# Edge stage: k rows for the last four edge groups fetched by indirect DMA instead of one-hot matmuls

A Trainium2 kernel in raw Bass, reviewed for correctness before it was run.

## The reference

~~~python
import numpy as np
import jax
import jax.numpy as jnp
def _softmax(x, axis=-1):
    return jax.nn.softmax(x, axis=axis)
def _gelu(x):
    return jax.nn.gelu(x, approximate=True)
def _silu(x):
    return jax.nn.silu(x)
def _sigmoid(x):
    return jax.nn.sigmoid(x)
def _layernorm(x, axis=-1, eps=1e-05):
    m = jnp.mean(x, axis=axis, keepdims=True)
    v = jnp.var(x, axis=axis, keepdims=True)
    return (x - m) / jnp.sqrt(v + eps)
def _scatter_add(tgt, idx, src, axis=0):
    return tgt.at[idx].add(src)
def _segment_sum(src, seg, n):
    return jax.ops.segment_sum(src, seg, n)
kernel_name = 'mk_sandwich_d1_jaxref_r8_13f8a5'
def setup_inputs(seed: int=0):
    np.random.seed(seed)
    _w = jnp.asarray
    def _L0_attn_setup():
        import jax, jax.numpy as jnp
        import numpy as np
        HEADS, DIM_HEAD, LANDMARKS, PINV_ITERS = (8, 64, 32, 6)
        WQK_DIM = 32
        CONV_K = 33
        def moore_penrose_pinv(x, iters):
            I = jnp.eye(x.shape[-1], dtype=x.dtype)
            abs_x = jnp.abs(x)
            scale = jnp.max(abs_x.sum(-1)) * jnp.max(abs_x.sum(-2))
            z = jnp.swapaxes(x, -1, -2) / scale
            for _ in range(iters):
                xz = x @ z
                z = 0.25 * z @ (13 * I - xz @ (15 * I - xz @ (7 * I - xz)))
            return z
        def nystrom_attention(x, qkv_w, out_w, out_b, conv_w):
            b, n, d = x.shape
            h, dh, m = (HEADS, DIM_HEAD, LANDMARKS)
            scale = dh ** (-0.5)
            qkv = x @ qkv_w
            q, k, v = jnp.split(qkv, 3, axis=-1)
            split = lambda t: t.reshape(b, n, h, dh).transpose(0, 2, 1, 3)
            q, k, v = (split(q) * scale, split(k), split(v))
            l = n // m
            q_l = q.reshape(b, h, m, l, dh).mean(axis=3)
            k_l = k.reshape(b, h, m, l, dh).mean(axis=3)
            attn1 = jax.nn.softmax(jnp.einsum('bhid,bhjd->bhij', q, k_l), axis=-1)
            attn2 = jax.nn.softmax(jnp.einsum('bhid,bhjd->bhij', q_l, k_l), axis=-1)
            attn3 = jax.nn.softmax(jnp.einsum('bhid,bhjd->bhij', q_l, k), axis=-1)
            attn2_inv = moore_penrose_pinv(attn2, PINV_ITERS)
            out = attn1 @ (attn2_inv @ (attn3 @ v))
            pad = CONV_K // 2
            res = jax.lax.conv_general_dilated(v, conv_w, window_strides=(1, 1), padding=((pad, pad), (0, 0)), dimension_numbers=('NCHW', 'OIHW', 'NCHW'), feature_group_count=h)
            out = out + res
            out = out.transpose(0, 2, 1, 3).reshape(b, n, h * dh)
            return out @ out_w + out_b
        def _reference_tuple_inner(dense, adj_rows, adj_cols, adj_vals, wq, wk, wv_w, wv_b, qkv_w, out_w, out_b, conv_w):
            b, n, d = dense.shape
            xg = nystrom_attention(dense, qkv_w, out_w, out_b, conv_w)
            enc = xg[0] + dense
            q = enc @ wq
            k = enc @ wk
            scores = jnp.einsum('bid,bjd->bij', q, k) / jnp.sqrt(jnp.float32(WQK_DIM))
            data = scores[0]
            contrib = adj_vals * data[adj_rows, adj_cols]
            A_raw = jax.ops.segment_sum(contrib, adj_rows, num_segments=n)
            alpha = jax.nn.softmax(A_raw)
            value = dense @ wv_w + wv_b
            xl = alpha[:, None] * value
            wei = jax.nn.sigmoid(-xl)
            sw = wei * wei
            xo = xl * 2 * sw + 2 * enc * (1 - sw)
            return (xo, A_raw)
        key = jax.random.key(seed)
        ks = jax.random.split(key, 12)
        n, d, E = (1024, 128, 16384)
        inner = HEADS * DIM_HEAD
        s = lambda fan: (1.0 / np.sqrt(fan)).astype(np.float32) if isinstance(fan, np.ndarray) else np.float32(1.0 / np.sqrt(fan))
        return {'dense': jax.random.normal(ks[0], (1, n, d), jnp.float32), 'adj_rows': jax.random.randint(ks[1], (E,), 0, n), 'adj_cols': jax.random.randint(ks[2], (E,), 0, n), 'adj_vals': jax.random.uniform(ks[3], (E,), jnp.float32), 'wq': jax.random.normal(ks[4], (d, WQK_DIM), jnp.float32) * s(d), 'wk': jax.random.normal(ks[5], (d, WQK_DIM), jnp.float32) * s(d), 'wv_w': jax.random.normal(ks[6], (d, d), jnp.float32) * s(d), 'wv_b': jnp.zeros((d,), jnp.float32), 'qkv_w': jax.random.normal(ks[7], (d, 3 * inner), jnp.float32) * s(d), 'out_w': jax.random.normal(ks[8], (inner, d), jnp.float32) * s(inner), 'out_b': jnp.zeros((d,), jnp.float32), 'conv_w': jax.random.normal(ks[9], (HEADS, 1, CONV_K, 1), jnp.float32) * s(CONV_K)}
    _L0_attn_in = _L0_attn_setup()
    def _L0_ffn_setup():
        import jax, jax.numpy as jnp
        import numpy as np
        B, L, D = (4, 64, 128)
        E, TOP_K = (16, 4)
        F = 4 * D
        key = jax.random.key(seed)
        ks = jax.random.split(key, 6)
        scale = 0.02
        return {'x': jax.random.normal(ks[0], (B, L, D), jnp.float32), 'keys': jax.random.normal(ks[1], (E, D), jnp.float32), 'w1': jax.random.normal(ks[2], (E, F, D), jnp.float32) * scale, 'b1': jnp.zeros((E, F), jnp.float32), 'w2': jax.random.normal(ks[3], (E, D, F), jnp.float32) * scale, 'b2': jnp.zeros((E, D), jnp.float32), 'rw': jax.random.normal(ks[4], (E, D), jnp.float32) * scale, 'rb': jnp.zeros((E,), jnp.float32)}
    _L0_ffn_in = _L0_ffn_setup()
    _d = {'L0_attn_dense': _L0_attn_in['dense'], 'L0_attn_adj_rows': _L0_attn_in['adj_rows'], 'L0_attn_adj_cols': _L0_attn_in['adj_cols'], 'L0_attn_adj_vals': _L0_attn_in['adj_vals'], 'L0_attn_wq': _L0_attn_in['wq'], 'L0_attn_wk': _L0_attn_in['wk'], 'L0_attn_wv_w': _L0_attn_in['wv_w'], 'L0_attn_wv_b': _L0_attn_in['wv_b'], 'L0_attn_qkv_w': _L0_attn_in['qkv_w'], 'L0_attn_out_w': _L0_attn_in['out_w'], 'L0_attn_out_b': _L0_attn_in['out_b'], 'L0_attn_conv_w': _L0_attn_in['conv_w'], 'L0_ffn_keys': _L0_ffn_in['keys'], 'L0_ffn_w1': _L0_ffn_in['w1'], 'L0_ffn_b1': _L0_ffn_in['b1'], 'L0_ffn_w2': _L0_ffn_in['w2'], 'L0_ffn_b2': _L0_ffn_in['b2'], 'L0_ffn_rw': _L0_ffn_in['rw'], 'L0_ffn_rb': _L0_ffn_in['rb']}
    _x0 = _d['L0_attn_dense']
    _d['L0_attn_dense'] = jax.random.normal(jax.random.fold_in(jax.random.key(seed), 1), (8, 512, 128), dtype=_x0.dtype)
    del _x0
    return _d
def reference(L0_attn_dense, L0_attn_adj_rows, L0_attn_adj_cols, L0_attn_adj_vals, L0_attn_wq, L0_attn_wk, L0_attn_wv_w, L0_attn_wv_b, L0_attn_qkv_w, L0_attn_out_w, L0_attn_out_b, L0_attn_conv_w, L0_ffn_keys, L0_ffn_w1, L0_ffn_b1, L0_ffn_w2, L0_ffn_b2, L0_ffn_rw, L0_ffn_rb):
    def _L0_attn_ref(dense, adj_rows, adj_cols, adj_vals, wq, wk, wv_w, wv_b, qkv_w, out_w, out_b, conv_w):
        import jax, jax.numpy as jnp
        import numpy as np
        HEADS, DIM_HEAD, LANDMARKS, PINV_ITERS = (8, 64, 32, 6)
        WQK_DIM = 32
        CONV_K = 33
        def moore_penrose_pinv(x, iters):
            I = jnp.eye(x.shape[-1], dtype=x.dtype)
            abs_x = jnp.abs(x)
            scale = jnp.max(abs_x.sum(-1)) * jnp.max(abs_x.sum(-2))
            z = jnp.swapaxes(x, -1, -2) / scale
            for _ in range(iters):
                xz = x @ z
                z = 0.25 * z @ (13 * I - xz @ (15 * I - xz @ (7 * I - xz)))
            return z
        def nystrom_attention(x, qkv_w, out_w, out_b, conv_w):
            b, n, d = x.shape
            h, dh, m = (HEADS, DIM_HEAD, LANDMARKS)
            scale = dh ** (-0.5)
            qkv = x @ qkv_w
            q, k, v = jnp.split(qkv, 3, axis=-1)
            split = lambda t: t.reshape(b, n, h, dh).transpose(0, 2, 1, 3)
            q, k, v = (split(q) * scale, split(k), split(v))
            l = n // m
            q_l = q.reshape(b, h, m, l, dh).mean(axis=3)
            k_l = k.reshape(b, h, m, l, dh).mean(axis=3)
            attn1 = jax.nn.softmax(jnp.einsum('bhid,bhjd->bhij', q, k_l), axis=-1)
            attn2 = jax.nn.softmax(jnp.einsum('bhid,bhjd->bhij', q_l, k_l), axis=-1)
            attn3 = jax.nn.softmax(jnp.einsum('bhid,bhjd->bhij', q_l, k), axis=-1)
            attn2_inv = moore_penrose_pinv(attn2, PINV_ITERS)
            out = attn1 @ (attn2_inv @ (attn3 @ v))
            pad = CONV_K // 2
            res = jax.lax.conv_general_dilated(v, conv_w, window_strides=(1, 1), padding=((pad, pad), (0, 0)), dimension_numbers=('NCHW', 'OIHW', 'NCHW'), feature_group_count=h)
            out = out + res
            out = out.transpose(0, 2, 1, 3).reshape(b, n, h * dh)
            return out @ out_w + out_b
        def _reference_tuple_inner(dense, adj_rows, adj_cols, adj_vals, wq, wk, wv_w, wv_b, qkv_w, out_w, out_b, conv_w):
            b, n, d = dense.shape
            xg = nystrom_attention(dense, qkv_w, out_w, out_b, conv_w)
            enc = xg[0] + dense
            q = enc @ wq
            k = enc @ wk
            scores = jnp.einsum('bid,bjd->bij', q, k) / jnp.sqrt(jnp.float32(WQK_DIM))
            data = scores[0]
            contrib = adj_vals * data[adj_rows, adj_cols]
            A_raw = jax.ops.segment_sum(contrib, adj_rows, num_segments=n)
            alpha = jax.nn.softmax(A_raw)
            value = dense @ wv_w + wv_b
            xl = alpha[:, None] * value
            wei = jax.nn.sigmoid(-xl)
            sw = wei * wei
            xo = xl * 2 * sw + 2 * enc * (1 - sw)
            return (xo, A_raw)
        return _reference_tuple_inner(dense, adj_rows, adj_cols, adj_vals, wq, wk, wv_w, wv_b, qkv_w, out_w, out_b, conv_w)[0]
    def _L0_ffn_ref(x, keys, w1, b1, w2, b2, rw, rb):
        import jax, jax.numpy as jnp
        import numpy as np
        B, L, D = (4, 64, 128)
        E, TOP_K = (16, 4)
        F = 4 * D
        diff = x[:, :, None, :] - keys
        dist2 = jnp.sum(diff * diff, axis=-1)
        logits = -dist2 + jnp.einsum('bld,ed->ble', x, rw) + rb
        topv, topi = jax.lax.top_k(logits, TOP_K)
        w = jax.nn.softmax(topv, axis=-1)
        hidden = jax.nn.gelu(jnp.einsum('bld,efd->blef', x, w1) + b1, approximate=False)
        exp_out = jnp.einsum('blef,edf->bled', hidden, w2) + b2
        sel = jnp.take_along_axis(exp_out, topi[..., None], axis=2)
        fused = jnp.sum(w[..., None] * sel, axis=2)
        return fused
    x = L0_attn_dense
    x = x + _layernorm(_L0_attn_ref(_layernorm(x, axis=-1), L0_attn_adj_rows, L0_attn_adj_cols, L0_attn_adj_vals, L0_attn_wq, L0_attn_wk, L0_attn_wv_w, L0_attn_wv_b, L0_attn_qkv_w, L0_attn_out_w, L0_attn_out_b, L0_attn_conv_w), axis=-1)
    x = x + _layernorm(_L0_ffn_ref(_layernorm(x, axis=-1), L0_ffn_keys, L0_ffn_w1, L0_ffn_b1, L0_ffn_w2, L0_ffn_b2, L0_ffn_rw, L0_ffn_rb), axis=-1)
    return x
_drawn_inputs = setup_inputs
def setup_inputs(seed=0):
    import zlib
    import numpy as np
    out = dict(_drawn_inputs(seed))
    spreads = {'L0_attn_wv_b': (0.0, 0.8),
     'L0_attn_out_b': (0.0, 0.1),
     'L0_ffn_b1': (0.0, 0.1),
     'L0_ffn_b2': (0.0, 0.1),
     'L0_ffn_rb': (0.0, 0.8)}
    factors = {'L0_attn_adj_vals': 3.797,
     'L0_attn_wq': 4.042,
     'L0_attn_wk': 4.391,
     'L0_attn_wv_w': 3.844,
     'L0_ffn_rw': 2.833}
    for name, (base, spread) in spreads.items():
        noise = np.random.default_rng([zlib.crc32(name.encode()), seed]).standard_normal(out[name].shape)
        drawn = base * np.exp(spread * noise) if base else spread * noise
        out[name] = jnp.asarray(drawn.astype(out[name].dtype))
    for name, factor in factors.items():
        out[name] = (out[name] * factor).astype(out[name].dtype)
    return out
~~~

## The kernel before

This version passed the check below.

Parts that the change does not touch are left out, as marked.

~~~python
import concourse.bass as bass
from concourse import mybir
from contextlib import ExitStack
def sandwich_kernel(nc, dense, adj_rows, adj_cols, adj_vals, wq, wk, wv_w, wv_b, qkv_w, wq_t, wk_t, out_w, out_b,
                    conv_pad, keys_t, w1_t, b1_t, w2_t, b2, rw_t, rb, out):
    fp32 = mybir.dt.float32
    bf16 = mybir.dt.bfloat16
    fp16 = mybir.dt.float16
    i32 = mybir.dt.int32
    ALU = mybir.AluOpType
    ACT = mybir.ActivationFunctionType
    AX = mybir.AxisListType
    P = 128
    B, N, D = dense.shape
    NT = N // P
    T = B * NT
    H, DH, L = 8, 64, 32
    LW = N // L
    HG = P // L
    HP = H // 2
    G2 = H // HG
    PINV = 6
    KC = 33
    HALO = KC // 2
    WIN = P + 2 * HALO
    BAND_CUTS = [min(N, H * WIN - c) for c in range(0, H * WIN, N)]
    EDGES = adj_rows.shape[0]
    EC = EDGES // P
    EG = 8
    EACT = 2
    NG = EC // EG
    QK = wq.shape[1]
    NS = 3
    E, TOPK = keys_t.shape[1], 4
    F = w1_t.shape[2]
    FC = F // P
    EPS = 1e-5
    S = 2
    TS = T // S
    JT = TS * TOPK
    NI = JT + E - 1
    JALL, IALL = S * JT, S * NI
    XW = D + 2 * E
    RING = 8
    SLOTS = 32
    YSLOTS = 44
    LEAD = 1
    GRP = 4
    XR = 24
    XSEM = 12
    WR = 4
    JB = JT // GRP
    AHEAD, LATE, KEPT = 9, 5, YSLOTS // GRP
    EB = 4
    HB = 2
    TK = NT * TOPK
    POOL_PRE = NT + 1
    ctx = ExitStack()
    with ctx:
        def sb(name, shape, dt=fp32):
            return ctx.enter_context(nc.sbuf_tensor(name, shape, dt))
        def sem(name):
            return ctx.enter_context(nc.semaphore(name))
# ... lines 64 to 88 left out
        BT = P // E
# ... lines 90 to 103 left out
        iota_r = sb("iota_r", [P, N], fp16)
        stats = sb("stats", [P, T, 6])
        mv = sb("mv", [P, T, 2])
        std = sb("std", [P, T])
        rstd = sb("rstd", [P, T])
        xlT = sb("xlT", [P, B * L])
        EDGE_OC, EDGE_OR = EDGES // 2, EDGES // 2 + NT * EG * P
        WB = F + FC
        shared = sb("shared", [P, max(EDGE_OR + EG * N, E * (WB + FC * D))])
        colb = shared[:, 0:EDGE_OC].bitcast(fp16)
        oh_c = shared[:, EDGE_OC:EDGE_OR].bitcast(bf16).rearrange("p (a c n) -> p a c n", a=2, c=NT)
        oh_r = shared[:, EDGE_OR:EDGE_OR + EG * N].bitcast(bf16).rearrange("p (a j n) -> p a j n", a=2, j=EG)
        EDGE_OR1 = EDGE_OR + EG * N // 2
        qlT, klT = [shared[:, EDGE_OR1 + i * HP * B * L:EDGE_OR1 + (i + 1) * HP * B * L]
                    .rearrange("p (c n) -> p c n", c=HP) for i in range(2)]
        p1 = xnT[:, 2 * N:4 * N].rearrange("p (a j) -> p a j", j=L)
        p3 = xnT[:, 4 * N:6 * N].rearrange("p (g n) -> p g n", g=G2)
        p3T = xnT[:, 6 * N:8 * N].rearrange("p (g t n) -> p g t n", g=G2, t=NT)
        band_up = shared[:, EDGE_OC:EDGE_OC + H * WIN].rearrange("p (h m) -> p h m", h=H)
        outT = shared[:, EDGE_OR1:EDGE_OR1 + NT * N].rearrange("p (c n) -> p c n", c=NT)
        w2_sb = shared[:, E * WB:E * (WB + FC * D)].rearrange("p (e c d) -> p e c d", e=E, c=FC)
        BH = B // S
        XL = 2 * BH * D
        xl = [m[:, a:a + n * XL // 2].rearrange("p (a b d) -> p a b d", a=n, b=BH)
              for m, a, n in ((xnT, 0, 2), (shared, WR * WB, NT))]
        sg = [m[:, a:a + 2 * XL].rearrange("p (a b d) -> p a b d", a=NT, b=BH)
              for m, a in ((xnT, XL), (shared, WR * WB + 2 * XL))]
        TE = TS * E
# ... lines 132 to 149 left out
        xgb = att[:, 4, :].rearrange("p (t d) -> p t d", t=NT)
        encT = att[:, 5, :]
        q_tok = att[:, 6, 0:NT * QK].rearrange("p (t q) -> p t q", t=NT)
        araw = sb("araw", [P, NT])
        kf = sb("kf", [P, NT, QK])
        kres = sb("kres", [P, NT, QK])
        ksp = sb("ksp", [P, NT, NS, QK], bf16)
        idx_i = sb("idx_i", [P, 2, EC], i32)
        idx_f = sb("idx_f", [P, 2, EC])
        neg = sb("neg", [P, EC])
        vals = sb("vals", [P, EC])
        colT = sb("colT", [P, EC], fp16)
        col_dram = nc.dram_tensor("col_dram", [EDGES], fp16, kind="Internal").ap()
        kv, kvr = [xnT[:, i * N:(i + 1) * N].rearrange("p (a j q) -> p a j q", a=2, j=EG) for i in range(2)]
        kvs = xnT[:, 2 * N:2 * N + EG * NS * QK].bitcast(bf16).rearrange("p (a j n q) -> p a j n q", a=2, j=EG, n=NS)
        prod = xnT[:, 4 * N:4 * N + NT * NS * QK].rearrange("p (t n q) -> p t n q", t=NT, n=NS)
        row_away = xnT[:, 6 * N:7 * N].bitcast(fp16).rearrange("p (a n) -> p a n", n=N)
        asc = sb("asc", [P, 4])
        aexp = sb("aexp", [P, NT])
        alpha = sb("alpha", [P, NT])
        nalpha = sb("nalpha", [P, NT])
        shift = sb("shift", [P, T])
        nmr = sb("nmr", [P, T])
        attf = att[:, :, :].rearrange("p a n -> p (a n)")
        taken = [0]
# ... lines 175 to 180 left out
        top8 = of_att(TS * 8).rearrange("p (t k) -> p t k", t=TS)
        topi = of_att(TS * 8).bitcast(mybir.dt.uint32).rearrange("p (t k) -> p t k", t=TS)
        chosen_b = of_att(TE // 2).bitcast(bf16).rearrange("p (t e) -> p t e", t=TS)
        pos, lane, tile_of, pos_i, lane_i = [of_att(TS * TOPK).rearrange("p (t k) -> p t k", t=TS) for _ in range(5)]
# ... lines 185 to 187 left out
        YW = 2 * D
# ... lines 189 to 206 left out
        xd = [nc.dram_tensor(f"xd{h}", [P * TS, XW], fp32, kind="Internal").ap() for h in range(S)]
        yd = nc.dram_tensor("yd", [TOPK * P * T, D], fp32, kind="Internal").ap()
# ... lines 209 to 211 left out
        HOT = TOPK * P // 2
# ... lines 213 to 236 left out
        w1b = nc.dram_tensor("w1b", [P, E, WB], fp32, kind="Internal").ap()
# ... lines 238 to 240 left out
        YCHUNKS = TS * D // YW
        yk = shared[:, 0:TOPK * TS * D].rearrange("p (k n) -> p k n", k=TOPK)
        YCUTS = [b * NT for b in range(BH + 1)]
        Y_PE = (1, 3)
# ... lines 245 to 247 left out
        bank = [ctx.enter_context(nc.psum_tensor(f"bank{i}", [P, 512], fp32)) for i in range(8)]
# ... lines 249 to 273 left out
        ohc_ready, ohr_ready, kg_ps, kv_ready, kvu_ready, kvr_ready, kvs_ready, g_done = [sem(s) for s in (
            "ohc_ready", "ohr_ready", "kg_ps", "kv_ready", "kvu_ready", "kvr_ready", "kvs_ready",
            "g_done")]
        alpha_ps, arow_ready, aexp_ready = [sem(s) for s in ("alpha_ps", "arow_ready", "aexp_ready")]
# ... lines 278 to 287 left out
        gT_ps, gT_ready, own_ready = sem("gT_ps"), sem("gT_ready"), sem("own_ready")
        xg_in, y_out = [[sem(f"{s}{i}") for i in range(n)] for s, n in (("xg_in", XSEM), ("y_out", RING))]
        xgT_ps, xgT_ready, up_ps, h_ready, down_ps, y_ready = [sem(s) for s in (
            "xgT_ps", "xgT_ready", "up_ps", "h_ready", "down_ps", "y_ready")]
        w1_in = [sem(f"w1_in{s}") for s in range(WR)]
        yk_in, pool_done = [sem(f"yk_in{i}") for i in range(3 + len(YCUTS) - 1)], sem("pool_done")
        out_ready, out_done = sem("out_ready"), sem("out_done")
        block = ctx.enter_context(nc.Block())
        def tok(t):
            return slice(t * P, (t + 1) * P)
        def loaded(b):
            return min(b, 2 + b // 4)
        def freed(eng, sem, count):
            if count > 0:
                eng.wait_ge(sem, count)
        def step_of(n):
            return n // JT * NI + n % JT
        def tile_at(i):
            return i // NI * JT + min(i % NI, JT - 1)
        def brought(i):
            if i < NI:
                return min(JT, tile_at(i) + 2 + min(i, LEAD)) + min(max(0, i - NI + 3 + LEAD), 2 + LEAD)
            return min(JALL, tile_at(i) + 2 + LEAD)
        def hots_of(i):
            j = i - HOT_STEP
            return TS + j if 0 <= j < TS else None
        HOT_STEP, LIST_STEP = 44, 69
        def x2T_bank(b):
            return bank[b % 2] if b < BH else bank[5]
        def bias_bank(q):
            return bank[2 + 4 * (q % 2)] if q < 4 else bank[4]
        def of_steps(eng, row, i, most):
            at = i // NI * P + i % NI
            _, r = nc.values_load_multi_w_load_instructions(
                row[0:1, at:at + min(EB, NI - i % NI)], engines=[eng.engine], min_val=0, max_val=most,
                skip_runtime_bounds_check_because="the experts are clamped to 0..E-1 when the row is made, "
                                                  "the slots are taken modulo SLOTS or YSLOTS")
            return list(r)
# ... lines 326 to 333 left out
        def owns(eng, i):
            return of_steps(eng, own_row, i, YSLOTS * 2 * E - 1)
        def over_b(ap, t):
            return ap[:, :, :].rearrange("p (b t) d -> p t b d", t=NT)[:, t, :, :]
        def over_part(ap, t, h):
            return over_b(ap, t)[:, h * BH:(h + 1) * BH, :]
        def tiles(h):
# ... lines 341 to 355 left out
        def _(sp):
# ... lines 357 to 360 left out
            sp.dma_start(wvb_row[:, :], wv_b.rearrange("(a d) -> a d", a=1).broadcast_to([P, D])).then_inc(wv_in, 16)
            sp.dma_start(band_up[:, :, :], bass.AP(tensor=conv_pad.tensor, offset=0,
                                                   ap=[[1, P], [conv_pad.shape[1], H], [1, WIN]])).then_inc(band_in, 16)
            sp.dma_start(idx_i[:, 0, :], adj_rows.rearrange("(p c) -> p c", p=P)).then_inc(edge_in, 16)
            sp.dma_start(idx_i[:, 1, :], adj_cols.rearrange("(p c) -> p c", p=P)).then_inc(edge_in, 16)
            sp.dma_start(vals[:, :], adj_vals.rearrange("(p c) -> p c", p=P)).then_inc(edge_in, 16)
            sp.dma_start(wqkv_sb[:, :], qkv_w).then_inc(wqkv_in, 16)
            for w_sb, w in ((wqT_sb, wq_t), (wkT_sb, wk_t)):
# ... lines 369 to 376 left out
            sp.dma_start(rwT[:, :], rw_t).then_inc(ffnc_in, 16)
            sp.dma_start(rb_row[:, :], rb.rearrange("(a d) -> a d", a=1).broadcast_to([P, E])).then_inc(ffnc_in, 16)
            sp.dma_start(w1b[:, :, 0:F], w1_t).then_inc(w_in, 16)
            sp.dma_start(w1b[:, :, F:WB], b1_t).then_inc(w_in, 16)
            sp.wait_ge(colT_ready, 1)
            sp.dma_start(col_dram.rearrange("(c e) -> c e", e=P), colT[:, :]).then_inc(col_moved, 16)
            sp.wait_ge(col_moved, 16)
            sp.dma_start(colb[:, :], col_dram.rearrange("(a e) -> a e", a=1).broadcast_to([P, EDGES]))\
              .then_inc(col_moved, 16)
            sp.wait_ge(const_ready, 2)
            for i in range(BT):
                sp.dma_start(b2_bd[i * E:(i + 1) * E, i * D:(i + 1) * D], b2).then_inc(ffnc_in, 16)
            sp.wait_ge(alpha_ps, 1)
            sp.dma_start(w2_sb, w2_t).then_inc(w_in, 16)
            def store_rows(h):
                sp.wait_ge(xn_ready, B + (h + 1) * BH)
                sp.wait_ge(gates_ready, 2 * h + 2)
                sp.dma_start(xd[h].rearrange("(p t) w -> p (t w)", p=P),
                             xrow[:, :, :].rearrange("p t w -> p (t w)")).then_inc(xd_done, 16)
            def result(b):
                sp.wait_ge(out_ready, b + 1)
                sp.dma_start(out[b, :, :].rearrange("(t p) d -> p t d", p=P), x[:, b * NT:(b + 1) * NT, :])\
                  .then_inc(out_done, 16)
            def first_weights(i, e):
                freed(sp, h_ready, i - WR + 1)
                sp.dma_start(w1_now[:, i % WR, :], w1b[:, bass.ds(e, 1), :].rearrange("p a f -> p (a f)"))\
                  .then_inc(w1_in[i % WR], 16)
            def finish(i):
# ... lines 405 to 412 left out
                      .then_inc(yk_at(0, c)[0], 16)
                elif j >= 44 and j % 4 == 0 and (j - 44) // 4 < BH:
                    result((j - 44) // 4)
            store_rows(0)
            sp.wait_ge(w_in, 48)
            sp.wait_ge(exp_ready, 1)
            for i in range(IALL):
                if i == NI:
                    sp.wait_ge(exp_ready, 3)
                if first_of_group(i):
                    group = experts(sp, i)
                if i == 2:
                    sp.wait_ge(xg_in[1], 16)
                first_weights(i, group[i % NI % EB])
                if i == HOT_STEP + 12:
                    store_rows(1)
                elif i >= NI:
                    finish(i)
            for s in range(RING):
                sp.wait_ge(y_out[s], 16 * JALL // RING)
            for c, (t, e) in enumerate(zip(YCUTS, YCUTS[1:])):
                sp.dma_start(yk[:, :, t * D:e * D], stored(1)[:, :, t * D:e * D]).then_inc(yk_at(1, c)[0], 16)
            for b in range(BH, B):
                result(b)
            sp.wait_ge(out_done, 16 * B)
        @block.gpsimd
        def _(pool):
# ... lines 440 to 475 left out
                               pattern=[[1, P]], channel_multiplier=-1)
            pool.memset(ones_b[:, :], 1.0)
            def iota(out, pattern, base, mult):
                return pool.iota(out, pattern=pattern, base=base, channel_multiplier=mult,
                                 allow_small_or_imprecise_dtypes=True)
            iota(code[:, :], [[0, S], [1, TS]], 0, TS)
            iota(ncode[:, :], [[0, S], [-1, TS]], 0, -TS)
            iota(row_of[:, :], [[P * TS, S], [1, TS]], 0, TS)
            iota(place[:, :], [[P, JT]], 0, 1)
            iota(iota_p[:, :], [[0, 1]], 0, 1).then_inc(const_ready, 1)
            pool.wait_ge(xg_ps, 1)
            iota(iota_x, [[1, P], [0, TK]], 0, 0).then_inc(const_ready, 1)
            pool.wait_ge(enc_ready, 1)
            for t in range(NT):
                if t == 0:
                    pool.wait_ge(gated_done, NT)
                elif t == 1:
                    pool.wait_ge(x2_ready, BH)
                elif t == NT - 1:
                    pool.wait_ge(gated_done, NT + 1)
                pool.wait_ge(sw_ready, NT + t + 1)
                step(pool.tensor_tensor(out=xl[1][:, t, :, :], in0=xl[1][:, t, :, :], in1=over_part(xn, t, 1),
                                        op=ALU.subtract))
                step(pool.tensor_tensor(out=xl[1][:, t, :, :], in0=xl[1][:, t, :, :], in1=sg[1][:, t, :, :],
                                        op=ALU.mult))
# ... lines 501 to 510 left out
            step(pool.tensor_tensor(out=xrow[:, :, D + E:XW], in0=part_of[1][:, :, :], in1=part_of[3][:, :, :], op=ALU.add))
            pool.wait_ge(gsum_ready, 1)
            pool.tensor_tensor(out=xrow[:, :, D:D + E], in0=gates[:, :, :],
                               in1=gsum[:, tiles(0)].unsqueeze(2).broadcast_to([P, TS, E]), op=ALU.mult)\
                .then_inc(gates_ready, 1)
            pool.tensor_tensor(out=gates[:, :, :], in0=gates[:, :, :],
                               in1=gsum[:, tiles(0)].unsqueeze(2).broadcast_to([P, TS, E]), op=ALU.mult)\
                .then_inc(gates_ready, 1)
            def rows(n):
                if n >= XR:
                    pool.wait_ge(own_ready, 3 * ((n - XR) // GRP) + 1)
                if n >= XSEM:
                    pool.wait_ge(xg_in[n % XSEM], 16 * (n // XSEM))
                pool.indirect_dma_start(out=xg[:, n % XR, :], out_offset=None, in_=xd[n // JT][:, :],
                                        in_offset=bass.IndirectOffsetOnAxis(ap=idx_src[:, n:n + 1], axis=0))\
                    .then_inc(xg_in[n % XSEM], 16)
            def results(m):
                pool.wait_ge(y_ready, step_of(m) + E)
                if m >= RING:
                    pool.wait_ge(y_out[m % RING], 16 * (m // RING))
                pool.indirect_dma_start(out=yd[:, :],
                                        out_offset=bass.IndirectOffsetOnAxis(ap=idx_dst[:, m:m + 1], axis=0),
                                        in_=yg[:, m % YSLOTS, :], in_offset=None).then_inc(y_out[m % RING], 16)
            pool.wait_ge(pool_done, POOL_PRE)
            pool.wait_ge(idx_ready, 1)
            pool.wait_ge(xd_done, 16)
            def gathers(b):
                for n in range(b * GRP, (b + 1) * GRP):
                    rows(n)
            def scatters(b):
                for m in range(b * GRP, (b + 1) * GRP):
# ... lines 542 to 563 left out
        def _(act):
# ... lines 565 to 657 left out
            act.activation(q_tok[:, :, :].rearrange("p t q -> p (t q)"), bank[2][:, 0:NT * QK], ACT.Copy,
                           scale=QK ** -0.5).then_inc(q_ready, 1)
            def split_1(pair, s):
                act.wait_ge(kv_ready, 2 * pair + s + 3)
                act.activation(kvs[:, s, :, 0, :], kv[:, s, :, :], ACT.Copy).then_inc(kvu_ready, 1)
            def split_2(pair, s):
                act.wait_ge(kvr_ready, 2 * pair + s + 1)
# ... lines 665 to 691 left out
            split_2(NG // 2 - 1, 0)
            act.wait_ge(g_done, NG)
            last_rows(NG // 2 - 1, 1)
            split_1(NG // 2 - 1, 1)
# ... lines 696 to 820 left out
        def _(dve):
# ... lines 822 to 874 left out
            values(1)
            batch_norm(6)
            values(2)
            batch_norm(7)
            xnT_copy(5)
            values(3)
            dve.wait_ge(edge_in, 48)
            step(v.tensor_copy(idx_f[:, :, :], idx_i[:, :, :]))
            step(v.tensor_scalar(neg[:, :], idx_f[:, 1, :], 0.0, float(N), ALU.is_lt, ALU.mult))
            step(v.tensor_tensor(out=idx_f[:, 1, :], in0=idx_f[:, 1, :], in1=neg[:, :], op=ALU.add))
            v.tensor_scalar(idx_f[:, 1, :], idx_f[:, 1, :], 0.0, float(N - 1), ALU.max, ALU.min)\
             .then_inc(colT_need, 1)
            values(4)
            dve.wait_ge(xl_ps, 1)
            v.tensor_copy(xlT[:, :], bank[7][:, 0:B * L]).then_inc(xl_ready, 1)
            xnT_copy(7)
            values(5)
            dve.wait_ge(const_ready, 2)
            for c in range(2):
                dve.wait_ge(kl_ps, c + 1)
                v.tensor_scalar(klT[:, 2 * c:2 * c + 2, :].rearrange("p c n -> p (c n)"), bank[6 + c][:, :],
                                1.0 / LW, None, ALU.mult).then_inc(kl_ready, 1)
            def shift_max(ps, dst, mx, out_sem):
                step(v.tensor_reduce(out=mx, in_=ps, axis=AX.X, op=ALU.max))
                v.tensor_tensor(out=dst, in0=ps, in1=mx.unsqueeze(2).broadcast_to(list(dst.shape)),
                                op=ALU.subtract).then_inc(out_sem, 1)
            def normalise_rows(p, s):
                step(v.tensor_reduce(out=s, in_=p, axis=AX.X, op=ALU.add))
                step(v.reciprocal(s, s))
                return v.tensor_tensor(out=p, in0=p, in1=s.unsqueeze(2).broadcast_to(list(p.shape)), op=ALU.mult)
# ... lines 905 to 907 left out
            for o in range(2):
                ins = v.tensor_scalar(of_pair(r1, o), bank[6 + o][:, 0:HP * L].rearrange("p (c l) -> p c l", l=L),
                                      DH ** -0.5, None, ALU.mult)
            ins.then_inc(r1_ready, 1)
            values(6)
# ... lines 913 to 921 left out
            step(v.tensor_reduce(out=a2s[:, :], in_=a2[:, :, :], axis=AX.X, op=ALU.add))
            v.tensor_reduce(out=mx2[:, 0:1], in_=a2s[:, :], axis=AX.X, op=ALU.max).then_inc(max_ready, 1)
            dve.wait_ge(xT_ps, 1)
            v.tensor_reduce(out=mx2[:, 1:2], in_=bank[0][:, :], axis=AX.X, op=ALU.max).then_inc(max_ready, 1)
            p3_max(0)
            dve.wait_ge(max_ps, 1)
# ... lines 928 to 930 left out
            step(v.reciprocal(sinv[:, 2:3], sinv[:, 2:3]))
            v.tensor_scalar(z[:, :, :], xT[:, :, :], sinv[:, 2:3], None, ALU.mult).then_inc(z_ready, 1)
            v.tensor_scalar(zT[:, :, :], a2[:, 0:G2, :], sinv[:, 2:3], None, ALU.mult).then_inc(zT_ready, 1)
            p3_max(1)
            def p1_max(h):
# ... lines 936 to 1030 left out
            dve.wait_ge(encT_k_q_ps, 2)
            step(v.tensor_copy(kf[:, :, :].rearrange("p c q -> p (c q)"), bank[3][:, 0:NT * QK]))
            step(v.tensor_copy(ksp[:, :, 0, :], kf[:, :, :]))
            step(v.tensor_tensor(out=kres[:, :, :], in0=kf[:, :, :], in1=ksp[:, :, 0, :], op=ALU.subtract))
            step(v.tensor_copy(ksp[:, :, 1, :], kres[:, :, :]))
            v.tensor_tensor(out=ksp[:, :, 2, :], in0=kres[:, :, :], in1=ksp[:, :, 1, :], op=ALU.subtract)\
             .then_inc(ksp_ready, 1)
            def one_hot_cols(pair, s):
                g = 2 * pair + s
                dve.wait_ge(kg_ps, 2 * pair + s + 1)
                for c in range(NT):
                    ins = v.tensor_scalar(oh_c[:, s, c, :], colb[:, bass.ds(g * (EG * P), EG * P)],
                                          iota_c[:, c:c + 1], None, ALU.is_equal)
                ins.then_inc(ohc_ready, 1)
            def one_hot_rows(pair, s):
                g = 2 * pair + s
                dve.wait_ge(g_done, 2 * pair + s + 1)
                for j in range(EG - EACT):
                    ins = v.tensor_scalar(oh_r[:, s, j, :], iota_r[:, :], idx_f[:, 0, bass.ds(g * EG + j, 1)], None,
                                          ALU.is_equal)
                ins.then_inc(ohr_ready, 1)
            def product(pair, s):
                g = 2 * pair + s
                dve.wait_ge(kg_ps, 2 * pair + s + 3)
                v.tensor_tensor(out=kv[:, s, :, :],
                                in0=bank[s][:, 0:EG * QK].rearrange("p (j q) -> p j q", j=EG),
                                in1=vals[:, bass.ds(g * EG, EG)].unsqueeze(2).broadcast_to([P, EG, QK]),
                                op=ALU.mult).then_inc(kv_ready, 1)
            def middle(pair, s):
                dve.wait_ge(kvu_ready, 2 * (2 * pair + s) + 1)
                v.tensor_tensor(out=kvr[:, s, :, :], in0=kv[:, s, :, :], in1=kvs[:, s, :, 0, :], op=ALU.subtract)\
                 .then_inc(kvr_ready, 1)
            def lower(pair, s):
                dve.wait_ge(kvu_ready, 2 * (2 * pair + s) + 2)
                v.tensor_tensor(out=kvs[:, s, :, 2, :], in0=kvr[:, s, :, :], in1=kvs[:, s, :, 1, :],
                                op=ALU.subtract).then_inc(kvs_ready, 1)
            def group(pair, s, left=2):
                product(pair, s)
                if left > 1:
                    one_hot_cols(pair + 1, s)
                middle(pair, s)
                if left > 0:
                    one_hot_rows(pair + (s + 1) // 2, (s + 1) % 2)
                lower(pair, s)
            dve.sem_inc(kv_ready, 2)
            with dve.Fori(0, NG // 2 - 1) as pair:
                group(pair, 0)
                group(pair, 1)
            group(NG // 2 - 1, 0, 1)
            group(NG // 2 - 1, 1, 0)
            enc(BH)
            enc(BH + 1)
            dve.wait_ge(alpha_ps, 1)
            dve.wait_ge(q_ready, 1)
            step(v.tensor_tensor(out=prod[:, :, :, :], in0=bank[4][:, 0:NT * NS * QK]
                                 .rearrange("p (t n q) -> p t n q", t=NT, n=NS),
                                 in1=q_tok[:, :, :].unsqueeze(2).broadcast_to([P, NT, NS, QK]), op=ALU.mult))
            step(v.tensor_reduce(out=araw[:, :], in_=prod[:, :, :, :].rearrange("p t n q -> p t (n q)"), axis=AX.X,
                                 op=ALU.add))
            v.tensor_reduce(out=asc[:, 0:1], in_=araw[:, :], axis=AX.X, op=ALU.max).then_inc(arow_ready, 1)
            dve.wait_ge(alpha_ps, 2)
            v.tensor_reduce(out=asc[0:1, 2:3], in_=bank[5][0:1, 0:P], axis=AX.X, op=ALU.max, negate=True)\
             .then_inc(arow_ready, 1)
            dve.wait_ge(alpha_ps, 3)
# ... lines 1095 to 1098 left out
            v.tensor_scalar(nalpha[:, :], aexp[:, :], asc[:, 0:1], -1.0, ALU.mult, ALU.mult).then_inc(alpha_ready, 1)
            v.tensor_scalar(alpha[:, :], aexp[:, :], asc[:, 0:1], None, ALU.mult).then_inc(alpha_ready, 1)
            enc(BH + 3).then_inc(enc_ready, 1)
            dve.wait_ge(alpha_ready, 2)
# ... lines 1103 to 1158 left out
            def norm_2(h):
# ... lines 1160 to 1163 left out
                dve.wait_ge(norm_ready, B + h + 1)
            def per_tile(ap, h):
                return ap[:, tiles(h)].unsqueeze(2).broadcast_to([P, TS, E])
            def per_expert(ap):
                return ap[:, :].unsqueeze(1).broadcast_to([P, TS, E])
            def logits_1(h):
# ... lines 1170 to 1268 left out
            def expert_row(h):
# ... lines 1270 to 1279 left out
                v.scalar_tensor_tensor(out=own_row[:, of], in0=y_row[:, of], scalar=float(2 * E), in1=made,
                                       op0=ALU.mult, op1=ALU.add).then_inc(exp_ready, 1)
            def first_hots(g, at, hots, n):
                v.tensor_tensor(out=hots[:, g, :, :], in0=iota_x[:, 0:n, :],
                                in1=at[:, g * TK:(g + 1) * TK].unsqueeze(1).broadcast_to([P, n, TK]),
# ... lines 1285 to 1454 left out
            def bring(g):
# ... lines 1456 to 1467 left out
                v.tensor_reduce(out=idx_dst[:, n:n + GRP], in_=own[:, s:s + GRP, E:2 * E], axis=AX.X, op=ALU.max)\
                 .then_inc(own_ready, 1)
            def y_add(i, at, own_at):
                dve.wait_ge(down_ps, i + 1)
                dve.wait_ge(own_ready, 3 * (tile_at(i) // GRP + 1))
# ... lines 1473 to 1539 left out
        def _(pe):
            mm = nc.tensor.matmul
            def transposes(dst, src, n, width=P):
                for t in range(n):
                    ins = nc.tensor.transpose(dst(t), src(t), ident[:, :])
                return ins
            def idle(n, at):
                for _ in range(n):
                    mm(bank[at][:, :], zeros[:, 0:P], zeros[:, :], start=True, stop=True)
# ... lines 1549 to 1598 left out
            value_product(B - 2)
            pe.wait_ge(colT_need, 1)
            pe.wait_ge(*xnT_of(B - 1))
            nc.tensor.transpose(bank[1][:, 0:P], idx_f[:, 1, :], ident[:, :]).then_inc(colT_ps, 1)
            def head(ap, h, cols=slice(None)):
                return ap[h % 2 * DH:(h % 2 + 1) * DH, h // 2, cols]
            pe.wait_ge(ql_ready, 2)
# ... lines 1606 to 1691 left out
            def beside(i, n):
# ... lines 1693 to 1716 left out
                else:
                    p1_T(i - 4)
            def by_head(done, out, at, lhsT, rhs, start=True, stop=True, width=L):
                for g in range(G2):
                    for h in range(HG):
# ... lines 1722 to 1769 left out
            for t in range(NT):
                ins = mm(bank[2][:, t * QK:(t + 1) * QK], encT[:, tok(t)], wq_sb[:, :], start=True, stop=True)
            ins.then_inc(encT_k_q_ps, 1)
            pe.sem_inc(kg_ps, 2)
            pe.sem_inc(g_done, 2)
            pe.wait_ge(ksp_ready, 1)
            mm(bank[4][:, 0:NT * NS * QK], zeros[:, 0:P], zeros[:, 0:NT * NS * QK], start=True, stop=False,
               skip_group_check=True)
            def gather(pair, s):
                pe.wait_ge(ohc_ready, 2 * pair + s + 1)
                pe.wait_ge(kv_ready, 2 * pair + s + 1)
                for j in range(EG):
                    for c in range(NT):
                        for n in range(NS):
                            ins = mm(bank[s][:, j * QK:(j + 1) * QK], oh_c[:, s, c, j * P:(j + 1) * P],
                                     ksp[:, c, n, :], start=(c == 0 and n == 0), stop=(c == NT - 1 and n == NS - 1))
                ins.then_inc(kg_ps, 1)
            def segment(pair, s):
                pe.wait_ge(ohr_ready, 2 * pair + s + 1)
                pe.wait_ge(ohr_act, 4 * pair + 2 * s + 2)
                pe.wait_ge(kvs_ready, 2 * pair + s + 1)
                for j in range(EG):
                    for c in range(NT):
                        ins = mm(bank[4][:, c * NS * QK:(c + 1) * NS * QK], oh_r[:, s, j, tok(c)],
                                 kvs[:, s, j, :, :].rearrange("p n q -> p (n q)"), start=False, stop=False,
                                 skip_group_check=True)
                ins.then_inc(g_done, 1)
            gather(0, 0)
            with pe.Fori(0, NG // 2 - 1) as pair:
                gather(pair, 1)
                segment(pair, 0)
                gather(pair + 1, 0)
                segment(pair, 1)
            gather(NG // 2 - 1, 1)
            segment(NG // 2 - 1, 0)
            segment(NG // 2 - 1, 1)
            mm(bank[4][:, 0:NT * NS * QK], zeros[:, 0:P], zeros[:, 0:NT * NS * QK], start=False, stop=True,
               skip_group_check=True).then_inc(alpha_ps, 1)
            idle(3, 7)
            pe.wait_ge(arow_ready, 1)
            mm(bank[5][0:1, 0:P], asc[:, 0:1], ident[:, :], start=True, stop=True).then_inc(alpha_ps, 1)
            pe.wait_ge(arow_ready, 2)
            mm(bank[6][:, 0:1], ones[0:1, :], asc[0:1, 2:3], start=True, stop=True).then_inc(alpha_ps, 1)
            pe.wait_ge(aexp_ready, 1)
            mm(bank[5][:, P:P + 1], ones[:, :], asc[:, 1:2], start=True, stop=True).then_inc(alpha_ps, 1)
            pe.wait_ge(comb_ready, 1)
            mm(bank[5][:, 0:E], ones[:, :], ksq[:, :], start=True, stop=True)
            mm(bank[5][:, E:2 * E], ones[:, :], comb[:, :], start=True, stop=True).then_inc(ksq_ps, 1)
# ... lines 1818 to 1822 left out
            def router(b):
# ... lines 1824 to 1826 left out
                for t in range(NT):
                    at = (b % BH * NT + t) * E
                    ins = mm(bank[4][:, at:at + E], xT_ring[:, b % 2, tok(t)], comb[:, :], start=True, stop=True)
                if b % BH == BH - 1:
                    ins.then_inc(logit_ps, 1)
# ... lines 1832 to 1836 left out
            def table(t):
                pe.wait_ge(hot_lane_ready, t + 1)
                pe.wait_ge(hot_ready, 2 * (t // NT) + 2 if t < TS else 2 * BH + 2 * (t - TS + 1))
                for k in range(TOPK):
                    g, c = t // NT, t % NT * TOPK + k
# ... lines 1842 to 1853 left out
            def bias_rows(q):
                pe.wait_ge(gT_ready, max(q, 1) if q < 4 else q + 2)
                mm(bias_bank(q)[:, :], gT[:, q % 4 // 2, :], b2_bd[:, (q % 2) * 512:(q % 2 + 1) * 512],
                   start=True, stop=True).then_inc(gT_ps, 1)
# ... lines 1858 to 1884 left out
                    prefix(1)
                elif i == HOT_STEP + 16:
                    step_experts(1)
                if hots_of(i - 1):
                    table(hots_of(i - 1))
            def finish(i):
                j = i - NI
                if j == 1:
                    gates_T(1)
                elif j in (4, 6, 8, 10):
                    bias_rows(4 + (j - 4) // 2)
            def rows_T(n):
                pe.wait_ge(xg_in[n % XSEM], 16 * (n // XSEM + 1))
                freed(pe, xgT_ready, n - 1)
                nc.tensor.transpose(bank[n % 2][:, 0:P], xg[:, n % XR, 0:D], ident[:, :]).then_inc(xgT_ps, 1)
            def up(i, at):
                pe.wait_ge(xgT_ready, tile_at(i) + 1)
                pe.wait_ge(w1_in[i % WR], 16 * (i // WR + 1))
                freed(pe, h_ready, i - 1)
                x_now = xgT[:, bass.ds(at, 1), :].rearrange("p a d -> p (a d)")
                for c in range(FC):
                    ins = mm(bank[2 + i % 2][:, tok(c)], w1_now[:, i % WR, tok(c)], x_now, start=True, stop=True)
                ins.then_inc(up_ps, 1)
            def down(i, e):
                pe.wait_ge(h_ready, i + 1)
                freed(pe, y_ready, i - 1)
                for c in range(FC):
                    ins = mm(bank[6 + i % 2][:, 0:D], hT[:, i % 2, tok(c)], w2_sb[:, bass.ds(e, 1), c, :]
                             .rearrange("p a d -> p (a d)"), start=(c == 0), stop=(c == FC - 1))
                ins.then_inc(down_ps, 1)
# ... lines 1915 to 1952 left out
def kernel(**inputs):
# ... lines 1954 to 1957 left out
    E, F, D = a["w1"].shape
    P, DH = 128, 64
    H = a["qkv_w"].shape[1] // (3 * DH)
    taps = a["conv_w"].reshape(H, -1)
    K = taps.shape[1]
# ... lines 1963 to 1974 left out
    args = {k: nc.dram_tensor(f"in_{k}", v.shape, mybir.dt.from_np(v.dtype), kind="ExternalInput").ap()
            for k, v in arrays.items()}
    args["out"] = nc.dram_tensor("out_x", a["dense"].shape, mybir.dt.float32, kind="ExternalOutput").ap()
# ... lines 1978 to 1981 left out
~~~

## The change

The edge stage gathers a row of k for every edge with one-hot matmuls, group by group. This version writes k to DRAM once and lets the otherwise idle GpSimd queue fetch the rows of the last four of the sixteen groups by indirect DMA while the first twelve still go through TensorE. VectorE then multiplies the fetched rows by the edge values directly, so those groups need no column one-hots and no gather matmuls, and the tail of the three-way split is reordered to overlap. The fetches borrow four of the existing `xg_in` semaphores, and a helper `landed` accounts for the offset in later waits.

~~~diff
--- before.py
+++ after.py
@@ -28,8 +28,10 @@
     EC = EDGES // P
     EG = 8
     EACT = 2
     NG = EC // EG
+    GP = 4
+    PP = (NG - GP) // 2
     QK = wq.shape[1]
     NS = 3
     E, TOPK = keys_t.shape[1], 4
     F = w1_t.shape[2]
@@ -112,8 +114,9 @@
         shared = sb("shared", [P, max(EDGE_OR + EG * N, E * (WB + FC * D))])
         colb = shared[:, 0:EDGE_OC].bitcast(fp16)
         oh_c = shared[:, EDGE_OC:EDGE_OR].bitcast(bf16).rearrange("p (a c n) -> p a c n", a=2, c=NT)
         oh_r = shared[:, EDGE_OR:EDGE_OR + EG * N].bitcast(bf16).rearrange("p (a j n) -> p a j n", a=2, j=EG)
+        kgp = early[:, 0:GP * EG * QK].rearrange("p (a j q) -> p a j q", a=GP, j=EG)
         EDGE_OR1 = EDGE_OR + EG * N // 2
         qlT, klT = [shared[:, EDGE_OR1 + i * HP * B * L:EDGE_OR1 + (i + 1) * HP * B * L]
                     .rearrange("p (c n) -> p c n", c=HP) for i in range(2)]
         p1 = xnT[:, 2 * N:4 * N].rearrange("p (a j) -> p a j", j=L)
@@ -158,8 +161,9 @@
         idx_f = sb("idx_f", [P, 2, EC])
         neg = sb("neg", [P, EC])
         vals = sb("vals", [P, EC])
         colT = sb("colT", [P, EC], fp16)
+        k_dram = nc.dram_tensor("k_dram", [N, QK], fp32, kind="Internal").ap()
         col_dram = nc.dram_tensor("col_dram", [EDGES], fp16, kind="Internal").ap()
         kv, kvr = [xnT[:, i * N:(i + 1) * N].rearrange("p (a j q) -> p a j q", a=2, j=EG) for i in range(2)]
         kvs = xnT[:, 2 * N:2 * N + EG * NS * QK].bitcast(bf16).rearrange("p (a j n q) -> p a j n q", a=2, j=EG, n=NS)
         prod = xnT[:, 4 * N:4 * N + NT * NS * QK].rearrange("p (t n q) -> p t n q", t=NT, n=NS)
@@ -299,8 +303,10 @@
             return min(b, 2 + b // 4)
         def freed(eng, sem, count):
             if count > 0:
                 eng.wait_ge(sem, count)
+        def landed(n):
+            return xg_in[n % XSEM], 16 * (n // XSEM + 1) + (16 * EG if n % XSEM < GP else 0)
         def step_of(n):
             return n // JT * NI + n % JT
         def tile_at(i):
             return i // NI * JT + min(i % NI, JT - 1)
@@ -385,8 +391,10 @@
               .then_inc(col_moved, 16)
             sp.wait_ge(const_ready, 2)
             for i in range(BT):
                 sp.dma_start(b2_bd[i * E:(i + 1) * E, i * D:(i + 1) * D], b2).then_inc(ffnc_in, 16)
+            sp.wait_ge(ksp_ready, 1)
+            sp.dma_start(k_dram.rearrange("(c p) q -> p c q", p=P), kf[:, :, :]).then_inc(edge_in, 16)
             sp.wait_ge(alpha_ps, 1)
             sp.dma_start(w2_sb, w2_t).then_inc(w_in, 16)
             def store_rows(h):
                 sp.wait_ge(xn_ready, B + (h + 1) * BH)
@@ -421,9 +429,9 @@
                     sp.wait_ge(exp_ready, 3)
                 if first_of_group(i):
                     group = experts(sp, i)
                 if i == 2:
-                    sp.wait_ge(xg_in[1], 16)
+                    sp.wait_ge(*landed(1))
                 first_weights(i, group[i % NI % EB])
                 if i == HOT_STEP + 12:
                     store_rows(1)
                 elif i >= NI:
@@ -484,8 +492,17 @@
             iota(place[:, :], [[P, JT]], 0, 1)
             iota(iota_p[:, :], [[0, 1]], 0, 1).then_inc(const_ready, 1)
             pool.wait_ge(xg_ps, 1)
             iota(iota_x, [[1, P], [0, TK]], 0, 0).then_inc(const_ready, 1)
+            pool.wait_ge(colT_need, 2)
+            pool.wait_ge(edge_in, 64)
+            for a in range(GP):
+                for j in range(EG):
+                    at = (NG - GP + a) * EG + j
+                    pool.indirect_dma_start(out=kgp[:, a, j, :], out_offset=None, in_=k_dram[:, :],
+                                            in_offset=bass.IndirectOffsetOnAxis(
+                                                ap=idx_i[:, 1, at:at + 1].bitcast(mybir.dt.uint32), axis=0))\
+                        .then_inc(xg_in[a], 16)
             pool.wait_ge(enc_ready, 1)
             for t in range(NT):
                 if t == 0:
                     pool.wait_ge(gated_done, NT)
@@ -519,9 +536,9 @@
             def rows(n):
                 if n >= XR:
                     pool.wait_ge(own_ready, 3 * ((n - XR) // GRP) + 1)
                 if n >= XSEM:
-                    pool.wait_ge(xg_in[n % XSEM], 16 * (n // XSEM))
+                    pool.wait_ge(*landed(n - XSEM))
                 pool.indirect_dma_start(out=xg[:, n % XR, :], out_offset=None, in_=xd[n // JT][:, :],
                                         in_offset=bass.IndirectOffsetOnAxis(ap=idx_src[:, n:n + 1], axis=0))\
                     .then_inc(xg_in[n % XSEM], 16)
             def results(m):
@@ -883,8 +900,10 @@
             step(v.tensor_scalar(neg[:, :], idx_f[:, 1, :], 0.0, float(N), ALU.is_lt, ALU.mult))
             step(v.tensor_tensor(out=idx_f[:, 1, :], in0=idx_f[:, 1, :], in1=neg[:, :], op=ALU.add))
             v.tensor_scalar(idx_f[:, 1, :], idx_f[:, 1, :], 0.0, float(N - 1), ALU.max, ALU.min)\
              .then_inc(colT_need, 1)
+            dve.wait_ge(colT_need, 1)
+            v.tensor_copy(idx_i[:, 1, :], idx_f[:, 1, :]).then_inc(colT_need, 1)
             values(4)
             dve.wait_ge(xl_ps, 1)
             v.tensor_copy(xlT[:, :], bank[7][:, 0:B * L]).then_inc(xl_ready, 1)
             xnT_copy(7)
@@ -1048,13 +1067,17 @@
                 for j in range(EG - EACT):
                     ins = v.tensor_scalar(oh_r[:, s, j, :], iota_r[:, :], idx_f[:, 0, bass.ds(g * EG + j, 1)], None,
                                           ALU.is_equal)
                 ins.then_inc(ohr_ready, 1)
-            def product(pair, s):
+            def product(pair, s, fetched=None):
                 g = 2 * pair + s
-                dve.wait_ge(kg_ps, 2 * pair + s + 3)
-                v.tensor_tensor(out=kv[:, s, :, :],
-                                in0=bank[s][:, 0:EG * QK].rearrange("p (j q) -> p j q", j=EG),
+                if fetched is None:
+                    dve.wait_ge(kg_ps, 2 * pair + s + 3)
+                    rows = bank[s][:, 0:EG * QK].rearrange("p (j q) -> p j q", j=EG)
+                else:
+                    dve.wait_ge(xg_in[fetched], 16 * EG)
+                    rows = kgp[:, fetched, :, :]
+                v.tensor_tensor(out=kv[:, s, :, :], in0=rows,
                                 in1=vals[:, bass.ds(g * EG, EG)].unsqueeze(2).broadcast_to([P, EG, QK]),
                                 op=ALU.mult).then_inc(kv_ready, 1)
             def middle(pair, s):
                 dve.wait_ge(kvu_ready, 2 * (2 * pair + s) + 1)
@@ -1072,13 +1095,20 @@
                 if left > 0:
                     one_hot_rows(pair + (s + 1) // 2, (s + 1) % 2)
                 lower(pair, s)
             dve.sem_inc(kv_ready, 2)
-            with dve.Fori(0, NG // 2 - 1) as pair:
+            with dve.Fori(0, PP - 1) as pair:
                 group(pair, 0)
                 group(pair, 1)
-            group(NG // 2 - 1, 0, 1)
-            group(NG // 2 - 1, 1, 0)
+            group(PP - 1, 0, 1)
+            product(PP - 1, 1)
+            middle(PP - 1, 1)
+            for a in range(GP):
+                product(PP + a // 2, a % 2, a)
+                lower(PP - 1 + (a + 1) // 2, (a + 1) % 2)
+                one_hot_rows(PP + a // 2, a % 2)
+                middle(PP + a // 2, a % 2)
+            lower(NG // 2 - 1, 1)
             enc(BH)
             enc(BH + 1)
             dve.wait_ge(alpha_ps, 1)
             dve.wait_ge(q_ready, 1)
@@ -1794,16 +1824,16 @@
                                  kvs[:, s, j, :, :].rearrange("p n q -> p (n q)"), start=False, stop=False,
                                  skip_group_check=True)
                 ins.then_inc(g_done, 1)
             gather(0, 0)
-            with pe.Fori(0, NG // 2 - 1) as pair:
+            with pe.Fori(0, PP - 1) as pair:
                 gather(pair, 1)
                 segment(pair, 0)
                 gather(pair + 1, 0)
                 segment(pair, 1)
-            gather(NG // 2 - 1, 1)
-            segment(NG // 2 - 1, 0)
-            segment(NG // 2 - 1, 1)
+            gather(PP - 1, 1)
+            for a in range(NG - 2 * PP + 2):
+                segment(PP - 1 + a // 2, a % 2)
             mm(bank[4][:, 0:NT * NS * QK], zeros[:, 0:P], zeros[:, 0:NT * NS * QK], start=False, stop=True,
                skip_group_check=True).then_inc(alpha_ps, 1)
             idle(3, 7)
             pe.wait_ge(arow_ready, 1)
@@ -1893,9 +1923,9 @@
                     gates_T(1)
                 elif j in (4, 6, 8, 10):
                     bias_rows(4 + (j - 4) // 2)
             def rows_T(n):
-                pe.wait_ge(xg_in[n % XSEM], 16 * (n // XSEM + 1))
+                pe.wait_ge(*landed(n))
                 freed(pe, xgT_ready, n - 1)
                 nc.tensor.transpose(bank[n % 2][:, 0:P], xg[:, n % XR, 0:D], ident[:, :]).then_inc(xgT_ps, 1)
             def up(i, at):
                 pe.wait_ge(xgT_ready, tile_at(i) + 1)
~~~

## The check

The check is the build for the chip, then a run in the instruction-level simulator with its race detector on. The run must end, and the outputs must be finite and agree with the reference within bounds. The ways it can end:

A. it passes
B. a data race: two accesses to the same memory (SBUF, PSUM or DRAM) that nothing orders, a PSUM bank conflict among them
C. a semaphore race: a wait that different increments can meet, or an increment or clear that is not ordered with a wait and can change what the wait sees
D. deadlock or hang: instructions wait on each other for ever, whether the build finds the cycle, the simulator stops, or the run times out
E. NaN or inf turns up in an output or on the way
F. wrong values: finite, but they differ from the reference by more than the check allows
G. a read of memory that was never written or still holds another tile's data, or an access out of bounds
H. the build refuses the kernel: no space, an operand or instruction that the hardware rules do not allow, or a check of the builder such as low-precision accumulation
I. the chip stops the program with an error

## The review, before the run

Numbers used: N=512, EC=128, EG=8, NG=16, GP=4, PP=6, QK=32, XSEM=12.

**Fetch path.** `kf[p,c]` holds token c*128+p, and the store through `"(c p) q -> p c q"` puts it in that row of `k_dram`. The store waits for `ksp_ready`, which follows the stepped write of `kf`. Pool waits for `edge_in` 64, which is 48 from the loads plus 16 from the store. The store is issued only after VectorE has passed its wait for 48, so its increment cannot satisfy that wait early. The indices are the clamped ones: `v.tensor_copy(idx_i[:, 1, :], idx_f[:, 1, :])` runs after a wait on `colT_need` 1, and Pool waits for 2. They lie in 0..511, inside `k_dram`. Column `at=(NG-GP+a)*EG+j` matches the `vals` slice and the chunk order of the old one-hots. The 32 fetches write all of `kgp`.

**xg_in reuse.** Each of `xg_in[0..3]` gets eight increments of 16. The product waits for the full 128, so no partial sum can pass. Later gathers start only after `enc_ready`, when VectorE has consumed all four groups. `landed(n)` adds 128 exactly where n%12<4. `landed(n-XSEM)` gives the old 16*(n//XSEM) plus that offset. SP's wait becomes 144. `bring` is not fully shown. The `xg` slots are recycled on `own_ready` alone, and that must also cover PE's transposes, so `bring` very probably waits on PE's transposes and not on `xg_in`.

**Group counts.** PE runs gather 0, then 1..10 in five trips, then 11. It runs segments 0..9 in the loop and six more, 10..15. VectorE's products 0..9 are in the loop, then 10, 11 and the fetched 12..15. Row one-hots reach 10 in the loop, then 11, then 12..15. Column one-hots stop at 11. `lower` runs 11..14 inside the last loop and 15 after it. Each `ohr_ready`, `kvs_ready` and `g_done` wait therefore finds its count.

**Order lost with the gathers.** Old products also implied, through PE order, that segment g-2 was over.
- `kv`: product 13 overwrites slot 1 after middle 11. `lower` 11, which lies between them, waits for `kvu_ready` 24, and that follows middle 11. The same holds for 14 and 15.
- `kvr`: middle 12 follows `one_hot_rows` 12, which waits for `g_done` 13. That means segment 10, which waited for `lower` 10.
- `kvs`: ACT's visible tail waits for `g_done` NG before `last_rows` and `split_1` of group 15. That is segment 13, so the slot is free without the gather. The hidden ACT loop should have the same form, since the old product never covered its row writes.

**Deadlock.** `lower` 11 needs split 2 of 11, which needs middle 11, already issued. Rows 12 need segment 10, which needs only `lower` 10, rows 10 and ACT's rows. Later trips repeat this. Pool and SP block only on things before the edge loop; SP's new wait precedes its older and later wait on `alpha_ps`.

**PSUM.** Banks 0 and 1 are guarded by `kv_ready` and `kg_ps` as before. Bank 4 keeps its opening and closing zero matmuls.

**Numerics and build.** Fetched k is plain fp32, where the old path summed three bf16 parts. Shapes agree, [P,8,32] on both sides. Thirty-two small fetches are outstanding at once, well inside the descriptor space as the Trainium skill's DMA page describes the rings.

**Least trusted place.** `kgp = early[:, 0:GP*EG*QK]` takes 1024 words of a buffer whose other tenants are not shown. `iota_x`, written by Pool just before and needed later, must lie elsewhere, and so must anything PE reads between the k and q products, such as `wq_sb`. Earlier attention readers are ordered: k depends on them or they precede it in PE order. Later writers are ordered too: ACT passes `kv_ready` 18, SP passes `alpha_ps`, and Pool passes `enc_ready`. An overlap with a live tenant would give a race or wrong values. Nothing visible indicates one.

Chances: A 0.70, B 0.11, C 0.04, D 0.04, E 0.01, F 0.04, G 0.02, H 0.03, I 0.01.
Forecast: A

## The result

The version passed the check. It also gave the right result on a Trainium2 chip.

## Which parts matter

Each of these was run through the same check:

- the change without its part at lines 389 to 488 (from `sp.wait_ge(alpha_ps, 1)`) of the kernel before: deadlocked ("DeadlockException: Deadlock detected! / simulate(): machine quiescent with 53 timeline(s) still parked — deadlock: /   core 0 I-11110: parked on DeviceAcquire { device: Engine { engine: PE, component: WAIT_STAGE }, role: OTHER, parts: DeviceParts { mask: 65535, mode: 0 } }")
- the change without its part at lines 523 to 887 (from `pool.wait_ge(xg_in[n % XSEM], 16 * (n // XSEM))`) of the kernel before: deadlocked ("DeadlockException: Deadlock detected! / simulate(): machine quiescent with 53 timeline(s) still parked — deadlock: /   core 0 I-11208: parked on DeviceAcquire { device: Engine { engine: PE, component: WAIT_STAGE }, role: OTHER, parts: DeviceParts { mask: 65535, mode: 0 } }")
- the change without its part at lines 1052 to 1080 (from `def product(pair, s):`) of the kernel before: deadlocked ("DeadlockException: Deadlock detected! / simulate(): machine quiescent with 41 timeline(s) still parked — deadlock: /   core 0 I-11193: parked on DeviceAcquire { device: Engine { engine: PE, component: WAIT_STAGE }, role: OTHER, parts: DeviceParts { mask: 65535, mode: 0 } }")

## Why

**The fetched rows arrive before they are read.** Pool issues eight indirect DMAs per group, each ending in `.then_inc(xg_in[a], 16)`. VectorE waits `dve.wait_ge(xg_in[fetched], 16 * EG)`, which is 128 and so all eight. Each group has its own semaphore, so no other group's increment can stand in for a missing one. The Trainium skill's DMA page says that only the full count means all data has landed. A wait of 16 could pass with rows missing (not run).

**By the code nothing else feeds that wait, and two runs fit.** Without the part at lines 389 to 488, the store of k and the fetches are gone. In code order VectorE reaches product 12 having issued middle 11 but not `lower` 11. It waits there for 128 on `xg_in[0]`. The only other increment comes from `rows`, behind `pool.wait_ge(enc_ready, 1)`, and VectorE gives `enc_ready` after the edge stage. By the code PE then stops at segment 11, wanting `kvs_ready` 12.

Without the part at lines 523 to 887, the index copy and its second `colT_need` increment are gone. Pool stops at `pool.wait_ge(colT_need, 2)`, before any fetch, and the same chain follows. Both messages, as printed, show an instruction parked on acquiring PE's wait stage; they name no semaphore.

**Source and indices.** `sp.wait_ge(ksp_ready, 1)` puts the store after `kf` is written. VectorE passes `dve.wait_ge(edge_in, 48)` earlier in its code than it gives `ksp_ready`. So the store's 16 can only be the last step to Pool's `edge_in` 64. `idx_i` holds the wrapped and clamped columns, 0 to 511.

**Both engines switch at group 12.** PE gathers 0 to 11: group 0 first, 1 to 10 in five loop trips, then 11. With the initial 2, `kg_ps` ends at 14. The run without lines 1052 to 1080 restored the old VectorE loop. Its product 12 waits for `kg_ps` 15, which PE never gives. There `lower` 11 and rows 12 are already issued, so by the code PE gets as far as segment 12, which needs `kvs_ready` 13. The segments still number 16: ten in the loop, then `NG - 2 * PP + 2` = 6.

**Slot reuse without the gather wait.** The old product of group g also implied that segment g-2 was over. `lower` g-2 now protects `kv` and `kvr` where ACT reads them: it waits for `kvu_ready` 2(g-2)+2, so ACT has done both splits of g-2. In VectorE order `lower` 10 precedes product 12 and middle 12, `lower` 11 precedes product 13, and so on. Moving `lower` 11 and `lower` 12 behind `one_hot_rows` 13 would be a deadlock by the code: rows 13 need segment 11, and segment 11 waits for `kvs_ready` 12 (not run). For `kvs`, ACT's printed tail waits for `g_done` NG, which is segment 13, before `split_1` of group 15.

**The borrowed semaphores.** `landed(n)` adds 128 where n % 12 < 4. With the old value, `rows_T(0)` would wait for 16, which the fetches have already met, and could read `xg` before its gather lands (not run).

**Not settled.** Each run removed several lines together. None isolates the `landed` offsets, the `idx_i` copy apart from its increment, or the PE loop bounds. That `early` is free during the edge stage, and that ACT's omitted loop guards `kvs`, rests on the clean pass under the race detector.

## On a chip

The version also gave the right result on a Trainium2 chip, so correctness there rests on that shown run. How it would behave over many runs with other DMA timing is shown by nothing here. The ordering of the fetches rests on waits for full completion counts in the code, which is what the skill's DMA page asks for.

## The review in hindsight

The forecast was right. The deciding steps were the group counts ("gather 0, then 1..10 in five trips, then 11", with VectorE's products 12 to 15 taken from the fetched rows) and the paragraph on order lost with the gathers. One left-out run supports the first: with VectorE's old loop restored beside PE's new one, the kernel deadlocked. The reverse was not run.

For `kvr` the review went through `one_hot_rows` 12, `g_done` 13 and segment 10. The chain is right and also covers the read by `lower` 10 itself. For ACT's read, the wait of `lower` 10 for `kvu_ready` 22 is a shorter route, and it has its like in every later group.

One step was looser than it looks: the remark that thirty-two fetches are "well inside the descriptor space as the Trainium skill's DMA page describes the rings" was given without a count. It turned out harmless. The doubt over `early` was fairly placed; the passing check, not a printed line, closes it.

## What to carry to other kernels

When work moves from one engine to a DMA queue, list what the old wait implied beyond its own data, such as a finished reader two groups back, and find the line that now gives each of those orders. Change the trip counts on both sides together: here restoring one side alone deadlocked. When a semaphore is borrowed for an earlier phase, raise every later wait on it by the borrowed amount, and check that the borrowed increments have all been waited for before a later one can start. Where several DMAs in flight together share a semaphore, wait for their full sum, since a smaller value does not say which of them has landed, and check that any further DMA on it is issued only behind that wait or another wait for the same sum.
